# A change to a kernel

A Trainium2 kernel in Tile for eight cores. Each change is traced through the code before it is run; then its result is given, and at the end why.

## The inputs

From the reference program:

~~~python
kernel_name = 'mk_xattn_ffn_d2_seqx_r8_2cc354'
~~~

The reference program's inputs, by name, type and shape, before any split over the cores:

~~~text
x: bfloat16 [2, 512, 128]
ctx_1024: bfloat16 [2, 77, 128]
L0_xattn_Wq: bfloat16 [128, 128]
L0_xattn_bq: bfloat16 [128]
L0_xattn_Wk: bfloat16 [128, 128]
L0_xattn_bk: bfloat16 [128]
L0_xattn_Wv: bfloat16 [128, 128]
L0_xattn_bv: bfloat16 [128]
L0_xattn_scale: bfloat16 [1, 1, 128]
L0_ffn_Wr: bfloat16 [8, 128]
L0_ffn_W1: bfloat16 [8, 512, 128]
L0_ffn_W2: bfloat16 [8, 128, 256]
L1_xattn_Wq: bfloat16 [128, 128]
L1_xattn_Wkv: bfloat16 [128, 256]
L1_ffn_W1: bfloat16 [512, 128]
L1_ffn_b1: bfloat16 [512]
L1_ffn_W2: bfloat16 [128, 512]
L1_ffn_b2: bfloat16 [128]
~~~

## The kernel

This version passes the check below.

~~~python
from concourse import bass, masks, mybir
F32 = mybir.dt.float32
BF = mybir.dt.bfloat16
I16 = mybir.dt.int16
ACT = mybir.ActivationFunctionType
ALU = mybir.AluOpType
AX = mybir.AxisListType
ENG = mybir.EngineType
J = 77
CORES = ("core_a", "core_b", "hbm")
def input_shard_spec():
    return {
        "x": ("core_a", ("core_b", "hbm"), None),
        "ctx_1024": ("core_a", None, None),
        "L0_ffn_W1": (CORES, None, None),
        "L0_ffn_W2": (CORES, None, None),
    }
def kernel(tc, ins, outs):
    nc = tc.nc
    V, S, PE, G_, SP = nc.vector, nc.scalar, nc.tensor, nc.gpsimd, nc.sync
    out = outs[0]
    PSUM = bass.MemoryType.PSUM
    with (
        tc.tile_pool(name="sb", bufs=1) as sb,
        tc.tile_pool(name="ps", bufs=2, space=PSUM) as ps,
        tc.manual_schedule(engines={ENG.PE, ENG.DVE, ENG.Activation, ENG.Pool, ENG.SP}),
    ):
        def T(shape, dt=BF, name=None):
            return sb.tile(list(shape), dt, name=name)
        def P(tag, shape=(128, 512), dt=F32):
            return ps.tile(list(shape), dt, name="p_" + tag, tag=tag)
        def cols(name, k):
            return T([128, k], F32, name=name)
        w1a = T([128, 2, 8, 256], name="w1a")
        w2a = T([128, 2, 8, 128], name="w2a")
        every = T([128, 8, 128], name="every")
        body(tc, nc, ins, out, T, P, cols, w1a, w2a, every)
def body(tc, nc, ins, out, T, P, cols, w1a, w2a, every):
    V, S, PE, G_, SP = nc.vector, nc.scalar, nc.tensor, nc.gpsimd, nc.sync
    sc = T([128, 1], name="sc")
    wz = T([128, 128], name="wz")
    ident = T([128, 128], name="ident")
    V.memset(wz[:], 0.0)
    V.memset(ident[:], 1.0)
    bkc = T([128, 1], name="bkc")
    bvb = T([128, 128], name="bvb")
    G_.dma_start(out=sc[:], in_=ins["L0_xattn_scale"][0].rearrange("a d -> d a"))
    G_.dma_start(out=bkc[:], in_=ins["L0_xattn_bk"][:].unsqueeze(1))
    G_.affine_select(out=ident[:], in_=ident[:], pattern=[[-1, 128]], compare_op=ALU.is_equal, fill=0.0,
                     base=0, channel_multiplier=1)
    G_.dma_start(out=bvb[:J], in_=ins["L0_xattn_bv"][:].unsqueeze(0).to_broadcast([J, 128]))
    with tc.collective(replica_groups=[list(range(8))], shared_outs=[w1a[:], w2a[:], every[:]], sems=3) as cc:
        sem_w1, sem_w2, sem_out = cc.sems
        ctx, x = T([128, 128], name="ctx"), T([128, 128], name="x")
        wk, wq, wv = (T([128, 128], name=n) for n in ("wk", "wq", "wv"))
        bqc = T([128, 1], name="bqc")
        b1r, b2r = T([1, 512], name="b1r"), T([1, 128], name="b2r")
        wr = T([8, 128], name="wr")
        w1 = T([128, 4, 128], name="w1")
        w2 = T([128, 256], name="w2")
        lq, lkv = T([128, 128], name="lq"), T([128, 256], name="lkv")
        f1, f2 = T([128, 4, 128], name="f1"), T([128, 512], name="f2")
        loads = (
            (x[:], ins["x"][0]),
            (ctx[:J], ins["ctx_1024"][0]),
            (wk[:], ins["L0_xattn_Wk"][:]),
            (wq[:], ins["L0_xattn_Wq"][:]),
            (wv[:], ins["L0_xattn_Wv"][:]),
            (bqc[:], ins["L0_xattn_bq"][:].unsqueeze(1)),
            (w1[:], ins["L0_ffn_W1"][0].rearrange("(b p) c -> p b c", b=4)),
            (w2[:], ins["L0_ffn_W2"][0]),
            (lq[:], ins["L1_xattn_Wq"][:]),
            (lkv[:], ins["L1_xattn_Wkv"][:]),
            (f1[:], ins["L1_ffn_W1"][:].rearrange("(p t) c -> p t c", t=4)),
            (f2[:], ins["L1_ffn_W2"][:]),
        )
        for o, i in loads:
            SP.dma_start(out=o, in_=i)
        S.preload_act_table_set("natural_log_exp_and_others")
        identf = T([128, 128], F32, name="identf")
        hm = T([128, 144], F32, name="hm")
        onesr = T([1, 128], name="onesr")
        onesf = T([128, 128], F32, name="onesf")
        onesc = T([128, 1], name="onesc")
        vaug = T([128, 144], name="vaug")
        m192 = cols("m192", 1)
        stats = {n: cols("st" + n, 12) for n in "abcd"}
        nhalf = cols("nhalf", 1)
        x3 = T([128, 129], F32, name="x3")
        V.memset(x3[:, 128:129], (128 * 1e-5) ** 0.5)
        V.memset(identf[:], 1.0)
        V.memset(hm[:], 1.0)
        for n in "abcd":
            V.memset(stats[n][:, 6:12], 0.0)
            V.memset(stats[n][:, 8:9], 128 * 1e-5)
        V.memset(nhalf[:], -0.5)
        V.memset(m192[:], -192.0)
        V.memset(onesr[:], 1.0)
        V.memset(onesc[:], 1.0)
        V.memset(vaug[:J, 128:144], 1.0)
        V.memset(onesf[:], 1.0)
        for ap, pat in ((hm[:, 0:128], [[8, 16], [0, 8]]), (hm[:, 128:144], [[8, 16]])):
            G_.affine_select(out=ap, in_=ap, pattern=[[-s, n] for s, n in pat],
                             compare_op=ALU.is_ge, fill=0.0, base=0, channel_multiplier=1)
            G_.affine_select(out=ap, in_=ap, pattern=pat,
                             compare_op=ALU.is_ge, fill=0.0, base=7, channel_multiplier=-1)
        G_.affine_select(out=identf[:], in_=identf[:], pattern=[[-1, 128]], compare_op=ALU.is_equal, fill=0.0,
                         base=0, channel_multiplier=1)
        cm = T([128, 129], name="cm")
        V.memset(cm[:, 128:129], 1.0 / 128)
        G_.tensor_scalar(out=cm[:, 0:128], in0=identf[:], scalar1=1.0, scalar2=-1.0 / 128, op0=ALU.mult, op1=ALU.add)
        G_.dma_start(out=wr[:], in_=ins["L0_ffn_Wr"][:])
        def moments(xin, name):
            st, ag = stats[name], cols("ag" + name, 2)
            V.bn_stats(out=st[:, 0:6], in_=xin)
            V.bn_aggr(out=ag[:], in_=st[:])
            return ag
        def rstd_act(ag, name):
            rs = cols("rs" + name, 2)
            S.activation(out=rs[:, 0:1], in_=ag[:, 1:2], func=ACT.Ln)
            S.activation(out=rs[:, 1:2], in_=rs[:, 0:1], func=ACT.Exp, scale=-0.5)
            return rs[:, 1:2]
        def rstd_pool(ag, name):
            rs = cols("rs" + name, 1)
            G_.tensor_tensor(out=rs[:], in0=ag[:, 1:2], in1=nhalf[:], op=ALU.pow)
            return rs[:]
        def norm(xin, m, rs, name):
            xn = T([128, 128], name="xn" + name)
            V.tensor_scalar(out=xn[:], in0=xin, scalar1=m, scalar2=rs, op0=ALU.subtract, op1=ALU.mult)
            pt = P("c", (128, 128), BF)
            PE.transpose(pt[:], xn[:], ident[:])
            return pt
        def xT(pt, name):
            xt = T([128, 128], name="xt" + name)
            V.tensor_copy(out=xt[:], in_=pt[:])
            return xt
        pz = P("w", (128, 512))
        def warm(n):
            for _ in range(n):
                PE.matmul(pz[:, 0:128], lhsT=wz[:], rhs=wz[:], start=True, stop=True)
        warm(19)
        stA, agA, rsA = stats["a"], cols("aga", 2), cols("rsA", 2)
        V.bn_stats(out=stA[:, 0:6], in_=x[:])
        V.bn_aggr(out=agA[:], in_=stA[:])
        pc = P("c", (128, J), BF)
        PE.transpose(pc[:], ctx[:J], ident[:J, :J])
        ctxT = T([128, J], name="ctxT")
        V.tensor_copy(out=ctxT[:], in_=pc[:])
        spc = cols("spc", 6)
        S.activation(out=spc[:, 0:1], in_=sc[:], func=ACT.Abs)
        S.activation(out=rsA[:, 0:1], in_=agA[:, 1:2], func=ACT.Ln)
        S.activation(out=spc[:, 1:2], in_=spc[:, 0:1], func=ACT.Exp, scale=-1.0)
        S.activation(out=rsA[:, 1:2], in_=rsA[:, 0:1], func=ACT.Exp, scale=-0.5)
        S.activation(out=spc[:, 2:3], in_=spc[:, 1:2], func=ACT.Ln, bias=1.0)
        bc = cols("bc", 2)
        V.tensor_scalar(out=bc[:, 0:1], in0=bkc[:], scalar1=1e-6, scalar2=None, op0=ALU.add)
        warm(4)
        pk = P("g", (128, J))
        PE.matmul(pk[:], lhsT=wk[:], rhs=ctxT[:], start=True, stop=True)
        k1, k2, k3, k6 = (T([128, J], name=n) for n in ("k1", "k2", "k3", "k6"))
        V.tensor_scalar(out=k1[:], in0=pk[:], scalar1=bc[:, 0:1], scalar2=1e-6, op0=ALU.add, op1=ALU.max)
        V.scalar_tensor_tensor(out=spc[:, 3:4], in0=sc[:], scalar=0.0, in1=spc[:, 2:3], op0=ALU.max, op1=ALU.add)
        V.tensor_tensor(out=k2[:], in0=k1[:], in1=k1[:], op=ALU.mult)
        S.activation(out=spc[:, 4:5], in_=spc[:, 3:4], func=ACT.Ln)
        r26 = T([128, 2], name="r26")
        rq = T([128, 1], name="rq")
        r6 = cols("r6", 1)
        S.activation(out=r26[:, 0:1], in_=spc[:, 4:5], func=ACT.Exp, scale=-2.0)
        S.activation(out=r26[:, 1:2], in_=spc[:, 4:5], func=ACT.Exp, scale=-6.0)
        S.activation(out=r6[:], in_=spc[:, 4:5], func=ACT.Exp, scale=-6.0)
        warm(9)
        ptA = norm(x[:], agA[:, 0:1], rsA[:, 1:2], "a")
        V.tensor_tensor(out=k3[:], in0=k2[:], in1=k1[:], op=ALU.mult)
        V.tensor_tensor(out=k6[:], in0=k3[:], in1=k3[:], op=ALU.mult)
        V.tensor_scalar(out=rq[:], in0=r26[:, 0:1], scalar1=1e12, scalar2=None, op0=ALU.mult)
        w1m, w2m = T([128, 2, 256], name="w1m"), T([128, 2, 128], name="w2m")
        pw1 = P("w", (128, 4, 128), BF)
        warm(2)
        pv = P("v", (128, 128))
        pw = P("g", (128, 128), BF)
        PE.matmul(pv[:J], lhsT=ctxT[:], rhs=wv[:], start=True, stop=True)
        PE.transpose(pw[:J], k3[:], ident[:])
        k3T = T([128, 128], name="k3T")
        pab = P("c", (128, 2))
        PE.matmul(pab[:J, 0:1], lhsT=k2[:], rhs=r26[:, 0:1], start=True, stop=True)
        PE.matmul(pab[:J, 1:2], lhsT=k6[:], rhs=r26[:, 1:2], start=True, stop=True)
        xt = xT(ptA, "a")
        V.tensor_scalar(out=bc[:, 1:2], in0=bqc[:], scalar1=1e-6, scalar2=None, op0=ALU.add)
        V.tensor_tensor(out=vaug[:J, 0:128], in0=pv[:J], in1=bvb[:J], op=ALU.add)
        lnk = cols("lnk", 4)
        S.activation(out=lnk[:J, 0:2], in_=pab[:J], func=ACT.Ln)
        S.copy(out=k3T[:J], in_=pw[:J])
        pq = P("v", (128, 128))
        PE.matmul(pq[:], lhsT=wq[:], rhs=xt[:], start=True, stop=True)
        S.activation(out=lnk[:J, 2:3], in_=lnk[:J, 1:2], func=ACT.Exp, scale=-0.5)
        S.activation(out=lnk[:J, 3:4], in_=lnk[:J, 0:1], func=ACT.Exp, scale=0.5)
        for b in range(4):
            PE.transpose(pw1[:, b, :], w1[:, b, :], ident[:])
        q1, q2, q3, q6 = (T([128, 128], name=n) for n in ("q1", "q2", "q3", "q6"))
        lw = T([128, 128], F32, name="lw")
        V.tensor_scalar(out=q1[:], in0=pq[:], scalar1=bc[:, 1:2], scalar2=1e-6, op0=ALU.add, op1=ALU.max)
        vs = T([128, 144], name="vs")
        V.tensor_scalar(out=vs[:J], in0=vaug[:J], scalar1=lnk[:J, 2:3], scalar2=lnk[:J, 3:4], op0=ALU.mult, op1=ALU.mult)
        pkv = P("g", (128, 144))
        warm(2)
        PE.matmul(pkv[:], lhsT=k3T[:J], rhs=vs[:J], start=True, stop=True)
        S.activation(out=lw[:], in_=q1[:], func=ACT.Ln)
        S.activation(out=q6[:], in_=lw[:], func=ACT.Exp, scale=6.0)
        V.tensor_tensor(out=q2[:], in0=q1[:], in1=q1[:], op=ALU.mult)
        V.tensor_tensor(out=q3[:], in0=q2[:], in1=q1[:], op=ALU.mult)
        S.copy(out=w1m[:].rearrange("c g f -> c (g f)"), in_=pw1[:].rearrange("c b p -> c (b p)"))
        cc.remote_dma_broadcast_einops(w1a[:], w1m[:], remote_sem=sem_w1, repeat="R c g f -> S c g R f")
        kvb = T([128, 144], name="kvb")
        V.scalar_tensor_tensor(out=kvb[:], in0=pkv[:], scalar=r6[:], in1=hm[:], op0=ALU.mult, op1=ALU.mult)
        pw2 = P("g", (128, 2, 128), BF)
        w2v = w2[:].rearrange("c (p h) -> c h p", h=2)
        for h in range(2):
            PE.transpose(pw2[:, h, :], w2v[:, h], ident[:])
        warm(2)
        pabq = P("c", (128, 2))
        PE.matmul(pabq[:, 0:1], lhsT=q2[:], rhs=rq[:], start=True, stop=True)
        PE.matmul(pabq[:, 1:2], lhsT=q6[:], rhs=r26[:, 1:2], start=True, stop=True)
        lnq = cols("lnq", 4)
        S.activation(out=lnq[:, 0:2], in_=pabq[:, 0:2], func=ACT.Ln)
        S.activation(out=lnq[:, 3:4], in_=lnq[:, 0:1], func=ACT.Exp, scale=-0.5)
        S.activation(out=lnq[:, 2:3], in_=lnq[:, 1:2], func=ACT.Exp, scale=0.5)
        S.preload_act_table_set("silu_and_others")
        warm(2)
        pn = P("c", (128, 144))
        PE.matmul(pn[:], lhsT=q3[:], rhs=kvb[:], start=True, stop=True)
        V.tensor_copy(out=w2m[:], in_=pw2[:])
        for h in range(2):
            cc.remote_dma_broadcast_einops(w2a[:, h], w2m[:, h, :], remote_sem=sem_w2,
                                           repeat="R (q t) c -> S (R q) t c", sizes={"q": 16, "t": 8})
        G_.dma_start(out=b1r[:], in_=ins["L1_ffn_b1"][:].unsqueeze(0))
        G_.dma_start(out=b2r[:], in_=ins["L1_ffn_b2"][:].unsqueeze(0))
        pl = P("v", (128, 128))
        PE.matmul(pl[:], lhsT=lq[:], rhs=cm[:, 0:128], start=True, stop=True)
        lqT = T([128, 128], name="lqT")
        pl2 = P("g", (128, J))
        PE.matmul(pl2[:], lhsT=lkv[:, 0:128], rhs=ctxT[:], start=True, stop=True)
        lk = T([128, J], name="lk")
        pwr = P("v", (128, 8), BF)
        PE.transpose(pwr[:], wr[:], ident[:8, :8])
        wrb = T([128, 8], name="wrb")
        warm(8)
        fsrc = (f1[:].rearrange("p t c -> p (t c)"), f2[:])
        fs = cols("fs", 6)
        fa = [T([128, 512], name=f"fa{i}") for i in range(2)]
        qa = [T([128, 512], name=f"qa{i}") for i in range(2)]
        qb = [T([128, 512], name=f"qb{i}") for i in range(2)]
        qt = [T([128, 4, 128], name=f"qt{i}") for i in range(2)]
        pm = P("g", (128, 2))
        def magnitude(i):
            for t in range(4):
                PE.matmul(pm[:, i:i + 1], lhsT=fa[i][:, t * 128:t * 128 + 128], rhs=onesc[:], start=(t == 0), stop=(t == 3))
        def absolute(i):
            V.tensor_scalar(out=fa[i][:].bitcast(I16), in0=fsrc[i].bitcast(I16), scalar1=0x7FFF, scalar2=None,
                            op0=ALU.bitwise_and)
        wrt = cols("wrt", 8)
        den = cols("den", 16)
        V.scalar_tensor_tensor(out=den[:], in0=lnq[:, 2:3].to_broadcast([128, 16]), scalar=lnq[:, 3:4],
                               in1=pn[:, 128:144], op0=ALU.mult, op1=ALU.add)
        V.tensor_copy(out=wrb[:], in_=pwr[:])
        rden = T([128, 16, 1], F32, name="rden")
        V.reciprocal(out=rden[:, :, 0], in_=den[:])
        V.tensor_copy(out=lk[:], in_=pl2[:])
        pwr = P("g", (128, 8))
        PE.matmul(pwr[:], lhsT=cm[:, 0:128], rhs=wrb[:], start=True, stop=True)
        warm(14)
        at = T([128, 16, 8], F32, name="at")
        V.tensor_tensor(out=at[:], in0=pn[:, 0:128].rearrange("p (h d) -> p h d", d=8),
                        in1=rden[:].to_broadcast([128, 16, 8]), op=ALU.mult)
        x1 = T([128, 128], F32, name="x1")
        V.tensor_copy(out=wrt[:], in_=pwr[:])
        V.tensor_tensor(out=x1[:], in0=at[:].rearrange("p h d -> p (h d)"), in1=x[:], op=ALU.add)
        px = P("v", (128, 128))
        PE.transpose(px[:], x1[:], identf[:])
        G = T([128, J], name="G")
        lvT = T([128, J], name="lvT")
        lv1 = T([128, 129], name="lv1")
        agB = moments(x1[:], "b")
        rB = rstd_pool(agB, "b")
        V.tensor_copy(out=lqT[:], in_=pl[:])
        absolute(0)
        absolute(1)
        warm(3)
        def quant(i):
            G_.tensor_scalar(out=qa[i][:], in0=fsrc[i], scalar1=fs[:, 4 + i:5 + i], scalar2=192.0, op0=ALU.mult, op1=ALU.add)
        def clip(i):
            V.tensor_scalar(out=qb[i][:], in0=qa[i][:], scalar1=193.0, scalar2=191.0, op0=ALU.min, op1=ALU.max)
        def flip(i, tag):
            p = P(tag, (128, 4, 128), BF)
            for t in range(4):
                src = qb[i][:, t * 128:(t + 1) * 128] if i == 0 else qb[i][:].rearrange("c (p t) -> c p t", t=4)[:, :, t]
                PE.transpose(p[:, t, :], src, ident[:])
            return p
        x1t = T([128, 128], F32, name="x1t")
        S.copy(out=x1t[:], in_=px[:])
        pv1 = P("v", (128, J))
        PE.matmul(pv1[:], lhsT=lkv[:, 128:256], rhs=ctxT[:], start=True, stop=True)
        plg = P("c", (128, 8))
        PE.matmul(plg[:], lhsT=x1t[:], rhs=wrt[:], start=True, stop=True)
        S.copy(out=lvT[:], in_=pv1[:])
        pG = P("g", (128, J))
        PE.matmul(pG[:], lhsT=lqT[:], rhs=lk[:], start=True, stop=True)
        S.activation(out=G[:], in_=pG[:], func=ACT.Copy, scale=float(128 ** -0.5))
        mx, rt = cols("mx", 8), cols("rt", 4)
        warm(6)
        ptB = norm(x1[:], agB[:, 0:1], rB, "b")
        pv2 = P("v", (128, 129))
        PE.matmul(pv2[:J], lhsT=lvT[:], rhs=cm[:], start=True, stop=True)
        S.copy(out=lv1[:J], in_=pv2[:J])
        warm(2)
        magnitude(0)
        magnitude(1)
        pms = cols("pms", 2)
        V.max(out=mx[:], in_=plg[:])
        V.tensor_scalar(out=rt[:, 0:1], in0=mx[:, 0:1], scalar1=mx[:, 1:2], scalar2=rB, op0=ALU.subtract, op1=ALU.mult)
        xt = xT(ptB, "b")
        S.activation(out=rt[:, 1:2], in_=rt[:, 0:1], func=ACT.Tanh, scale=0.5)
        S.copy(out=pms[:], in_=pm[:])
        ra, rb = T([128, 8, 1], F32, name="ra"), T([128, 8, 1], F32, name="rb")
        V.tensor_scalar(out=ra[:, :, 0], in0=plg[:], scalar1=mx[:, 1:2], scalar2=0.5, op0=ALU.is_ge, op1=ALU.mult)
        V.scalar_tensor_tensor(out=rb[:, :, 0], in0=plg[:], scalar=mx[:, 0:1], in1=ra[:, :, 0], op0=ALU.is_ge, op1=ALU.subtract)
        cc.wait_inc(sem_w1, 16, acquire=[w1a[:]])
        cc.wait_inc(sem_w2, 32, acquire=[w2a[:]])
        def w1blk(g, k, t):
            return w1a[:, g].rearrange("c r (q t) -> c (r q) t", t=16)[:, :, 4 * k + t]
        def gate(k):
            pg = P("g", (128, 4, 128))
            for t in range(4):
                PE.matmul(pg[:, t, :], lhsT=w1blk(1, k, t), rhs=xt[:], start=True, stop=True)
            s = T([128, 4, 128], name=f"silu{k}")
            S.activation(out=s[:], in_=pg[:], func=ACT.Silu)
            return s
        def val(k, tag="v"):
            p = P(tag, (128, 4, 128))
            for t in range(4):
                PE.matmul(p[:, t, :], lhsT=w1blk(0, k, t), rhs=xt[:], start=True, stop=True)
            return p
        po = P("c", (128, 128))
        def down(k, a, a2=None):
            for t in range(4):
                src = a if a2 is None or t < 2 else a2
                PE.matmul(po[:], lhsT=src[:, t, :], rhs=w2a[:, t % 2, 2 * k + t // 2, :], start=(k + t == 0), stop=(k + t == 6))
        def prod(k, s, p):
            a = T([128, 4, 128], name=f"sv{k}")
            V.tensor_tensor(out=a[:], in0=p, in1=s[:], op=ALU.mult)
            return a
        def weigh(k, a, eng=V):
            b = T([128, 4, 128], name=f"act{k}")
            eng.tensor_tensor(out=b[:], in0=a[:], in1=rwb[:].to_broadcast([128, 4, 128]), op=ALU.mult)
            return b
        PE.matmul(pz[:, 0:128], lhsT=w1a[:, 1, 0, 0:128], rhs=wz[:], start=True, stop=True)
        pg0 = P("g", (128, 4, 128))
        s0 = T([128, 4, 128], name="silu0")
        a0 = T([128, 4, 128], name="sv0")
        p0 = P("v", (128, 4, 128))
        for t in range(4):
            PE.matmul(pg0[:, t, :], lhsT=w1blk(1, 0, t), rhs=xt[:], start=True, stop=True)
        for t in range(4):
            PE.matmul(p0[:, t, :], lhsT=w1blk(0, 0, t), rhs=xt[:], start=True, stop=True)
        for h in range(2):
            S.activation(out=s0[:, 2 * h:2 * h + 2], in_=pg0[:, 2 * h:2 * h + 2], func=ACT.Silu)
        rw = T([128, 8, 16], BF, name="rw")
        V.scalar_tensor_tensor(out=rw[:], in0=rb[:].to_broadcast([128, 8, 16]), scalar=rt[:, 1:2],
                               in1=ra[:].to_broadcast([128, 8, 16]), op0=ALU.mult, op1=ALU.add)
        prw = P("c", (128, 128))
        rwb = T([128, 1, 128], BF, name="rwb")
        s1 = gate(1)
        p1 = val(1)
        PE.matmul(prw[:], lhsT=rw[:].rearrange("p e q -> p (e q)"), rhs=ident[:], start=True, stop=True)
        V.tensor_tensor(out=a0[:, 0:2], in0=p0[:, 0:2], in1=s0[:, 0:2], op=ALU.mult)
        V.tensor_tensor(out=a0[:, 2:4], in0=p0[:, 2:4], in1=s0[:, 2:4], op=ALU.mult)
        S.copy(out=rwb[:, 0, :], in_=prw[:])
        s2 = gate(2)
        p2 = val(2, "w")
        a1 = prod(1, s1, p1[:])
        b0 = weigh(0, a0, G_)
        s3 = gate(3)
        p3 = val(3)
        v3 = T([128, 4, 128], name="v3")
        S.copy(out=v3[:], in_=p3[:])
        pm2 = P("c", (128, 2))
        PE.matmul(pm2[:], lhsT=onesf[:], rhs=pms[:], start=True, stop=True)
        b1 = T([128, 4, 128], name="act1")
        b1w = T([128, 4, 128], name="act1v")
        def weigh1(lo, hi, eng, o):
            eng.tensor_tensor(out=o[:, lo:hi], in0=a1[:, lo:hi], in1=rwb[:].to_broadcast([128, hi - lo, 128]), op=ALU.mult)
        weigh1(0, 2, G_, b1)
        a2 = prod(2, s2, p2[:])
        weigh1(2, 3, V, b1w)
        b2 = weigh(2, a2)
        S.preload_act_table_set("natural_log_exp_and_others")
        a3 = prod(3, s3, v3[:])
        weigh1(3, 4, V, b1w)
        b3 = weigh(3, a3)
        V.tensor_scalar(out=fs[:, 2:4], in0=pm2[:], scalar1=1.0 / 65536, scalar2=1e-8, op0=ALU.mult, op1=ALU.max)
        V.reciprocal(out=fs[:, 4:6], in_=fs[:, 2:4])
        quant(0)
        quant(1)
        warm(4)
        down(0, b0)
        warm(2)
        down(2, b2)
        down(1, b1, b1w)
        down(3, b3)
        warm(6)
        x2b = T([128, 128], name="x2b")
        x2 = T([128, 128], F32, name="x2")
        V.tensor_tensor(out=x2b[:], in0=po[:], in1=x1[:], op=ALU.add)
        agC = moments(x2b[:], "c")
        V.scalar_tensor_tensor(out=x2[:], in0=po[:], scalar=agC[:, 0:1], in1=x1[:], op0=ALU.subtract, op1=ALU.add)
        pt = P("c", (128, 128), BF)
        PE.transpose(pt[:], x2b[:], ident[:])
        warm(5)
        x2T = T([128, 128], name="x2T")
        S.copy(out=x2T[:], in_=pt[:])
        rC = rstd_act(agC, "c")
        pS = P("c", (128, J))
        PE.matmul(pS[:], lhsT=x2T[:], rhs=G[:], start=True, stop=True)
        sm = cols("sm", 4)
        V.tensor_reduce(out=sm[:, 0:1], in_=pS[:], axis=AX.X, op=ALU.max, negate=True)
        V.tensor_tensor(out=sm[:, 3:4], in0=sm[:, 0:1], in1=rC, op=ALU.mult)
        clip(0)
        warm(8)
        fl0 = flip(0, "g")
        pr = T([128, J], name="pr")
        S.activation(out=pr[:], in_=pS[:], func=ACT.Exp, bias=sm[:, 3:4], scale=rC, accum_out=sm[:, 1:2])
        S.preload_act_table_set("gelu_and_others")
        clip(1)
        def shift(i, p):
            V.tensor_scalar(out=qt[i][:], in0=p[:], scalar1=192.0, scalar2=None, op0=ALU.subtract)
        pT = P("c", (128, 128), BF)
        PE.transpose(pT[:J], pr[:], ident[:])
        prT = T([128, 128], name="prT")
        V.tensor_copy(out=prT[:J], in_=pT[:J])
        V.reciprocal(out=sm[:, 2:3], in_=sm[:, 1:2])
        shift(0, fl0)
        pO = P("c", (128, 129))
        PE.matmul(pO[:], lhsT=prT[:J], rhs=lv1[:J], start=True, stop=True)
        pF = P("v", (128, 128))
        PE.matmul(pF[:], lhsT=onesr[:], rhs=b2r[:], start=True, stop=False)
        b1v = b1r[:].rearrange("a (p t) -> a p t", t=4)
        ph = [P("g", (128, 2, 128)) for _ in range(2)]
        for t in range(4):
            PE.matmul(ph[t // 2][:, t % 2, :], lhsT=b1v[:, :, t], rhs=onesr[:], start=(t % 2 == 0), stop=False)
        fl1 = flip(1, "w")
        warm(12)
        V.scalar_tensor_tensor(out=x3[:, 0:128], in0=pO[:, 0:128], scalar=sm[:, 2:3], in1=x2[:], op0=ALU.mult, op1=ALU.add)
        sq = T([128, 129], F32, name="sq")
        ssD, rsD, m3 = cols("ssD", 1), cols("rsD", 1), cols("m3", 1)
        V.scalar_tensor_tensor(out=sq[:], in0=x3[:], scalar=1.0, in1=x3[:], op0=ALU.mult, op1=ALU.mult, accum_out=ssD[:])
        G_.tensor_tensor(out=rsD[:], in0=ssD[:], in1=nhalf[:], op=ALU.pow)
        V.scalar_tensor_tensor(out=m3[:], in0=pO[:, 128:129], scalar=sm[:, 2:3], in1=agC[:, 0:1], op0=ALU.mult, op1=ALU.add)
        shift(1, fl1)
        xnD = T([128, 128], name="xnD")
        V.tensor_scalar(out=xnD[:], in0=x3[:, 0:128], scalar1=rsD[:], scalar2=float(128 ** 0.5), op0=ALU.mult, op1=ALU.mult)
        ptD = P("c", (128, 128), BF)
        PE.transpose(ptD[:], xnD[:], ident[:])
        warm(4)
        xt = xT(ptD, "d")
        hs = []
        for k in range(2):
            for t in (2 * k, 2 * k + 1):
                PE.matmul(ph[k][:, t % 2, :], lhsT=qt[0][:, t, :], rhs=xt[:], start=False, stop=(t % 2 == 1))
            h = T([128, 2, 128], name=f"h{k}")
            S.activation(out=h[:], in_=ph[k][:], func=ACT.Gelu)
            hs.append(h)
        for k in range(2):
            for t in range(2):
                PE.matmul(pF[:], lhsT=hs[k][:, t, :], rhs=qt[1][:, 2 * k + t, :], start=False, stop=(k + t == 2))
        mine = T([128, 128], name="mine")
        V.scalar_tensor_tensor(out=mine[:], in0=pF[:], scalar=m3[:], in1=x3[:, 0:128], op0=ALU.add, op1=ALU.add)
        cc.remote_dma_broadcast_einops(every[:], mine[:], remote_sem=sem_out, repeat="R (a b) f -> S (R a) b f", sizes={"a": 16, "b": 8})
        cc.wait_inc(sem_out, 16, acquire=[every[:]])
    SP.dma_start(out=out[:, :, :].flatten_outer_dims().rearrange("(p b) d -> p b d", b=8), in_=every[:])
~~~

## The check

Each version is built for the chip and then run in the instruction-level simulator with its race detector on. The run must end, and the outputs must be finite and agree with the reference within bounds. A version can fail by a data race, a semaphore race, a deadlock, NaN or inf, wrong values, a read of memory that it has not written, or a refusal by the build. The simulator fills memory that was never written with NaN and refuses most reads of bytes that still belong to an earlier tile. Tile gives a tile its slot at its first write; tiles of one tag take their slots in the order in which the code first writes them, while other ready work may be reordered; a deadlock over slots is found when the kernel is built.

## Change 1, to the kernel above

~~~diff
--- before.py
+++ after.py
@@ -33,7 +33,7 @@
             return T([128, k], F32, name=name)
         w1a = T([128, 2, 8, 256], name="w1a")
         w2a = T([128, 2, 8, 128], name="w2a")
-        every = T([128, 8, 128], name="every")
+        every = [T([128, 4, 128], name=f"every{h}") for h in range(2)]
         body(tc, nc, ins, out, T, P, cols, w1a, w2a, every)
 def body(tc, nc, ins, out, T, P, cols, w1a, w2a, every):
     V, S, PE, G_, SP = nc.vector, nc.scalar, nc.tensor, nc.gpsimd, nc.sync
@@ -49,8 +49,8 @@
     G_.affine_select(out=ident[:], in_=ident[:], pattern=[[-1, 128]], compare_op=ALU.is_equal, fill=0.0,
                      base=0, channel_multiplier=1)
     G_.dma_start(out=bvb[:J], in_=ins["L0_xattn_bv"][:].unsqueeze(0).to_broadcast([J, 128]))
-    with tc.collective(replica_groups=[list(range(8))], shared_outs=[w1a[:], w2a[:], every[:]], sems=3) as cc:
-        sem_w1, sem_w2, sem_out = cc.sems
+    with tc.collective(replica_groups=[list(range(8))], shared_outs=[w1a[:], w2a[:], every[0][:], every[1][:]], sems=4) as cc:
+        sem_w1, sem_w2, *sem_out = cc.sems
         ctx, x = T([128, 128], name="ctx"), T([128, 128], name="x")
         wk, wq, wv = (T([128, 128], name=n) for n in ("wk", "wq", "wv"))
         bqc = T([128, 1], name="bqc")
@@ -99,6 +99,9 @@
         V.memset(onesc[:], 1.0)
         V.memset(vaug[:J, 128:144], 1.0)
         V.memset(onesf[:], 1.0)
+        hs = [T([128, 4, 128], name=f"h{h}") for h in range(2)]
+        for h in range(2):
+            V.memset(hs[h][:, :, 64 - 64 * h:128 - 64 * h], 0.0)
         for ap, pat in ((hm[:, 0:128], [[8, 16], [0, 8]]), (hm[:, 128:144], [[8, 16]])):
             G_.affine_select(out=ap, in_=ap, pattern=[[-s, n] for s, n in pat],
                              compare_op=ALU.is_ge, fill=0.0, base=0, channel_multiplier=1)
@@ -440,12 +443,14 @@
         shift(0, fl0)
         pO = P("c", (128, 129))
         PE.matmul(pO[:], lhsT=prT[:J], rhs=lv1[:J], start=True, stop=True)
-        pF = P("v", (128, 128))
-        PE.matmul(pF[:], lhsT=onesr[:], rhs=b2r[:], start=True, stop=False)
+        pF = [P("v", (128, 128)) for _ in range(2)]
+        for h in range(2):
+            PE.matmul(pF[h][:], lhsT=onesr[:], rhs=b2r[:], start=True, stop=False)
         b1v = b1r[:].rearrange("a (p t) -> a p t", t=4)
-        ph = [P("g", (128, 2, 128)) for _ in range(2)]
-        for t in range(4):
-            PE.matmul(ph[t // 2][:, t % 2, :], lhsT=b1v[:, :, t], rhs=onesr[:], start=(t % 2 == 0), stop=False)
+        ph = [P("g", (128, 4, 64)) for _ in range(2)]
+        for h in range(2):
+            for t in range(4):
+                PE.matmul(ph[h][:, t, :], lhsT=b1v[:, :, t], rhs=onesr[:, 0:64], start=(t == 0), stop=False)
         fl1 = flip(1, "w")
         warm(12)
         V.scalar_tensor_tensor(out=x3[:, 0:128], in0=pO[:, 0:128], scalar=sm[:, 2:3], in1=x2[:], op0=ALU.mult, op1=ALU.add)
@@ -461,18 +466,23 @@
         PE.transpose(ptD[:], xnD[:], ident[:])
         warm(4)
         xt = xT(ptD, "d")
-        hs = []
-        for k in range(2):
-            for t in (2 * k, 2 * k + 1):
-                PE.matmul(ph[k][:, t % 2, :], lhsT=qt[0][:, t, :], rhs=xt[:], start=False, stop=(t % 2 == 1))
-            h = T([128, 2, 128], name=f"h{k}")
-            S.activation(out=h[:], in_=ph[k][:], func=ACT.Gelu)
-            hs.append(h)
-        for k in range(2):
-            for t in range(2):
-                PE.matmul(pF[:], lhsT=hs[k][:, t, :], rhs=qt[1][:, 2 * k + t, :], start=False, stop=(k + t == 2))
-        mine = T([128, 128], name="mine")
-        V.scalar_tensor_tensor(out=mine[:], in0=pF[:], scalar=m3[:], in1=x3[:, 0:128], op0=ALU.add, op1=ALU.add)
-        cc.remote_dma_broadcast_einops(every[:], mine[:], remote_sem=sem_out, repeat="R (a b) f -> S (R a) b f", sizes={"a": 16, "b": 8})
-        cc.wait_inc(sem_out, 16, acquire=[every[:]])
-    SP.dma_start(out=out[:, :, :].flatten_outer_dims().rearrange("(p b) d -> p b d", b=8), in_=every[:])
+        x3m = T([128, 128], F32, name="x3m")
+        V.tensor_scalar(out=x3m[:], in0=x3[:, 0:128], scalar1=m3[:], scalar2=None, op0=ALU.add)
+        mine = [T([128, 128], name=f"mine{h}") for h in range(2)]
+        for h in range(2):
+            r = slice(64 * h, 64 * h + 64)
+            for t in range(4):
+                PE.matmul(ph[h][:, t, :], lhsT=qt[0][:, t, :], rhs=xt[:, r], start=False, stop=(t == 3))
+            S.activation(out=hs[h][:, :, r], in_=ph[h][:], func=ACT.Gelu)
+        for h in range(2):
+            r = slice(64 * h, 64 * h + 64)
+            for t in range(4):
+                PE.matmul(pF[h][:], lhsT=hs[h][:, t, :], rhs=qt[1][:, t, :], start=False, stop=(t == 3))
+            V.tensor_tensor(out=mine[h][r], in0=pF[h][r], in1=x3m[r], op=ALU.add)
+            cc.remote_dma_broadcast_einops(every[h][:], mine[h][r], remote_sem=sem_out[h],
+                                           repeat="R (a b) f -> S (R a) b f", sizes={"a": 16, "b": 4})
+        for h in range(2):
+            cc.wait_inc(sem_out[h], 16, acquire=[every[h][:]])
+    ov = out[:, :, :].flatten_outer_dims().rearrange("(r h a b) d -> h r a (b d)", r=8, h=2, b=4)
+    for h in range(2):
+        SP.dma_start(out=ov[h], in_=every[h][:].rearrange("(r a) b f -> r a (b f)", r=8))
~~~

### Trace

1. The hunks in order.
 - `every` becomes two [128, 4, 128] bf16 tiles, 1024 bytes per partition each.
 - `shared_outs` gets four entries and `sems=4`; `*sem_out` is a list of two.
 - Two `hs` tiles [128, 4, 128] are allocated early, and half the columns of each are set to 0.
 - `pF` becomes two tiles of tag "v", and `ph` two tiles [128, 4, 64] of tag "g". Each is opened with bias matmuls.
 - The tail is split by token half: `x3m`, `mine[h]`, two broadcasts, two waits.
 - Output goes by two DMAs through `ov`, with the partitions of `every[h]` split as `(r a)`.

2. Does the unpacking agree with the counts? Four semaphores give `sem_w1`, `sem_w2` and two in `sem_out`, indexed 0 and 1. Each gets one broadcast and one `wait_inc(sem_out[h], 16, ...)`. The old single broadcast to `sem_out` was also met by 16, while `w2a` with two broadcasts on one semaphore waits for 32. The counts fit, and no increment for one half can meet the wait for the other.

3. Zero halves of `hs`. At h=0 the memset covers columns 64:128; at h=1, `64 - 64 * 1` gives 0:64. The Gelu writes `hs[h][:, :, r]`, 0:64 for h=0 and 64:128 for h=1. Together they cover all 128 columns for all four t, before `lhsT=hs[h][:, t, :]` reads them. No NaN enters the stationary operand. The names `h0` and `h1` replace the former tiles, whose allocation was removed.

4. Slots of tag "v". The late first writes run `p0`, `p1`, `p3`, `pF[0]`, `pF[1]`, over two slots. `pF[0]` follows `p1` and `pF[1]` follows `p3`, or the same pair the other way round. `p1` is last read by `prod(1, s1, p1[:])` and `p3` by `S.copy(out=v3[:], in_=p3[:])`. Both reads come well before the `down` matmuls on which these later results depend. Nothing before those reads needs `pF`, so no cycle forms.

5. Slots of tag "g". The order is `gate(3)`'s tile, `fl0`, `ph[0]`, `ph[1]`. `ph[0]` takes the slot freed by the Silu of gate 3, and `ph[1]` the one freed by `shift(0, fl0)`. That shift stands before the `ph` matmuls and needs only `fl0`, already written on PE. Does PE block ahead of something the shift needs? The Vector queue before it holds `clip(1)`, the `prT` copy and the reciprocal; their PE inputs, `pT` included, are issued earlier. It closes.

6. Accumulation bits. `ph[h]` takes 4 x 64 x 4 = 1024 bytes, inside one 2 KiB bank. At t=0 `start=True` clears the bank's bits and writes columns 0:64. At t=1, 2 and 3 the bits of columns 64:128, 128:192 and 192:256 are clear, so each matmul overwrites, as the Trainium skill's PSUM page states for a matmul without the first flag. Later `start=False` matmuls add `qt[0]` products with moving width 64. No second start reaches that bank in between, since two live tiles hold separate banks. `pF[h]` starts once with b2 on all 128 columns, then adds four products ending at t=3.

7. Bank conflicts. While ScalarE reads `ph[0]`, PE writes `ph[1]`, another bank. While VectorE reads `pF[0][r]`, PE writes `pF[1]`, also another bank. The matmul-to-read dependencies are tracked by the tile.

8. Values. Row n of `pF[h]` inside r is b2 + h·W2; rows outside are b2 only and are not read. `x3m` = x3 + m3 over 128 partitions, and `m3` is an fp32 [128, 1] written earlier on VectorE. The add takes `pF[h][r]` from PSUM and `x3m[r]` from SBUF, both starting at partition 0 or 64: one PSUM tensor input, legal. The sum equals the old expression up to rounding.

9. Broadcast shapes. `mine[h][r]` is 64 x 128 with a=16, b=4. The destination `(R a) b f` is 128 x 4 x 128. Partition 16R + a, slot b, holds token 64h + 4a + b of rank R. Only the written half of `mine[h]` is sent.

10. Output mapping. `(r h a b) d` with r=8, h=2, b=4 makes a = 1024/64 = 16. Row 128r + 64h + 4a + b matches step 9. For r=0, a=0, h=0 rows 0..3 go out; for r=7, a=15, h=1 rows 1020..1023. `ov[0]` and `ov[1]` are disjoint, and together they fill all 1024 rows.

11. Is the SBUF source of that DMA addressable? `rearrange("(r a) b f -> r a (b f)", r=8)` puts a partition step in dim 1: r steps 16 partitions, a steps one. The Trainium skill's DMA page warns that such a view builds and runs but takes partitions from dim 0 only, and continues inside the row on silicon. Read that way, partition 16r would be read at offsets 1024·a, past `every[h]`'s own row: wrong or unwritten bytes.

12. Against that, r and a are a plain split in original order: 16 steps of one partition, then the next r. The sequence is 0, 1, ..., 127, which collapses exactly into one [row, 128] dimension; the skill's example `(k p) f -> p k f` does not collapse in order. The lines do not show whether the lowering folds it. With flat indexing, folded or not, the right bytes are read. This stays the open risk.

13. Weighing: semaphores, slots, bits, shapes and initial writes all close. The riskiest access is `every[h][:].rearrange("(r a) b f -> r a (b f)", r=8)`; the in-order, collapsible split speaks for it. If it fails, stray bytes past the tile would be met first. A pass is narrowly the likelier forecast.

Verdict before the run: it passes the check (chance of passing: 58 in 100).

### Result

The version read memory that it had not written, or went out of bounds.

~~~text
concourse.bass_interp.WorkerFailure: Worker process crashed during simulation: 1 (exit code 1), 2 (exit code 1), 3 (exit code 1), 4 (exit code 1), 5 (exit code 1), 6 (exit code 1), 7 (exit code 1), 8 (exit code 1)
Worker 1 raised ValueError: every0_104: access pattern [[8192, 8], [1, 8192]] at element offset 0, with 2-byte elements, spans bytes [0, 16384) of each partition, counted from the tensor's first byte there, but the tensor's bytes there are [0, 1024). On trn2 a run past the end does not wrap into the next partition: it lands on whatever is allocated after the tensor in the same one. Keep the access inside the tensor, or allocate one tensor that covers the whole range
(The other workers' errors are in this exception's `raised`, and on stderr.)
~~~

## Trying a fix

Step 11 found it. In `every0_104`, [8192, 8] is r, 16 rows of 512 elements; [1, 8192] is a and (b f) merged, 16384 bytes against a row of 1024. Step 12's folding did not happen. Sixteen-partition slices leave partitions to dim 0, for both halves.

~~~diff
--- before.py
+++ after.py
@@ -486,3 +486,4 @@
     ov = out[:, :, :].flatten_outer_dims().rearrange("(r h a b) d -> h r a (b d)", r=8, h=2, b=4)
     for h in range(2):
-        SP.dma_start(out=ov[h], in_=every[h][:].rearrange("(r a) b f -> r a (b f)", r=8))
+        for r in range(8):
+            SP.dma_start(out=ov[h][r], in_=every[h][16 * r:16 * r + 16].rearrange("a b f -> a (b f)"))
~~~

Each source is now 16 partitions of 512 elements, 1024 bytes, inside its row, and each destination `ov[h][r]` is 16 by 512 with the same mapping. Sixteen disjoint DMAs cover 1024 rows. The new risks are the larger DMA count and a fault in the broadcast from partition 64 that the first error may have hidden; the counts of 16 and the slots were traced as closed, so a pass is likely. Chance of passing: 85 in 100.

The patched version passed the check.

The run confirms that slicing `every[h]` by 16 partitions cures the fault, and that the broadcast from partition 64 passes too; the patched version was not run on a chip. The token-half split, its two broadcasts and its two waits all stay. The patch adds no wait between engines. What it gives up is the single output DMA per half: two DMAs of 128 partitions become sixteen of 16.

## Why change 1 failed

The deciding rule is on the Trainium skill's DMA page, and the message applies it: in an SBUF operand of a DMA such as this one only dim 0 moves between partitions, and every later dim is a step inside the partition's row. Before the change `every[:]` was handed over whole, with 128 partitions in dim 0, and only the DRAM side was rearranged.

On a chip the output would be wrong too (not run): the DMA page reports on trn2 that such a source runs on into whatever is allocated after the tensor, so most output rows would be foreign bytes.

The trace in hindsight. Step 11 found the fault and quoted the right line and rule. Step 12 then argued against it, though it kept it as the open risk: it assumed that an in-order split "collapses exactly into one [row, 128] dimension" and that flat indexing gives the right bytes "folded or not".

Two things printed spoke against that. The Trainium skill's SBUF page says that the flat reading is the one that the chip does not follow. And the counts allow another fold: the step of a equals the length of (b f), so those two can merge and leave r alone in dim 0. Unfolded, dim 0 still steps 16 rows. Neither form has 128 partitions in dim 0. The contrast with the skill's `(k p) f -> p k f` was no defence, since the rule concerns any later dim that steps partitions.

Step 13 carried the error into the forecast. The patched version passes with the semaphore counts of step 2 and the row mapping of step 10 unchanged.

To carry over. When a change rearranges an SBUF operand of a plain `dma_start` so that the partition axis is split, write out the [step, count] pairs: only dim 0 reaches other partitions, even if the split is in order, so the blocking belongs on the DRAM side or in separate DMAs.
